# A change to a kernel

A Trainium2 kernel in Tile. Each change is traced through the code before it is run; then its result is given, and at the end why.

## The inputs

From the reference program:

~~~python
kernel_name = 'mk_adj_preln_d2_adj_256_8f8e17'
def setup_inputs(seed: int = 0):
    np.random.seed(seed)
    _w = jnp.asarray
    def _rec_inputs():
        import jax
        import jax.numpy as jnp
        _gk = jax.random.key(seed)
        x = -0.0005207 + 1.001 * jax.random.normal(jax.random.fold_in(_gk, 1), (8, 2048, 256), jnp.float32)
        _w = (1.0 + jnp.arange(2048, dtype=jnp.float32)) ** -0.5
        _w = _w / _w.mean()
        _pij = jnp.clip(0.0078125 * _w[:, None] * _w[None, :], 0.0, 1.0)
        _a = jax.random.uniform(jax.random.fold_in(_gk, 2), (2048, 2048)) < _pij
        adj = _a.astype(jnp.int32)
        return x, adj
    x, adj = _rec_inputs()
    def _L0_gnn_setup():
        import jax, jax.numpy as jnp
        import numpy as np
        import math
        CHUNK = 256
        NUM_HEADS = 4
        EPS = 1e-05
        key = jax.random.key(seed)
        ks = jax.random.split(key, 12)
        B, N, F = (4, 2048, 256)
        x = jax.random.normal(ks[0], (B, N, F), dtype=jnp.float32)
        adj_matrix = jax.random.randint(ks[1], (N, N), 0, 2, dtype=jnp.int32)
        s = 1.0 / math.sqrt(F)
        Wq = jax.random.normal(ks[2], (F, F), dtype=jnp.float32) * s
        bq = jnp.zeros((F,), dtype=jnp.float32)
        Wk = jax.random.normal(ks[3], (F, F), dtype=jnp.float32) * s
        bk = jnp.zeros((F,), dtype=jnp.float32)
        Wv = jax.random.normal(ks[4], (F, F), dtype=jnp.float32) * s
        bv = jnp.zeros((F,), dtype=jnp.float32)
        Wo = jax.random.normal(ks[5], (F, F), dtype=jnp.float32) * s
        bo = jnp.zeros((F,), dtype=jnp.float32)
        gamma = jnp.ones((F,), dtype=jnp.float32)
        beta = jnp.zeros((F,), dtype=jnp.float32)
        return {'x': x, 'adj_matrix': adj_matrix, 'Wq': Wq, 'bq': bq, 'Wk': Wk, 'bk': bk, 'Wv': Wv, 'bv': bv, 'Wo': Wo, 'bo': bo, 'gamma': gamma, 'beta': beta}
    _L0_gnn_all = _L0_gnn_setup()
    _L0_gnn_in = {k: v for k, v in _L0_gnn_all.items() if k in ('Wq', 'bq', 'Wk', 'bk', 'Wv', 'bv', 'Wo', 'bo', 'gamma', 'beta', )}
    del _L0_gnn_all
    def _L1_gnn_setup():
        import jax, jax.numpy as jnp
        import numpy as np
        IN_F = 256
        OUT_F = 256
        ALPHA = 0.01
        NEG_INF = -1000000000.0
        key = jax.random.key(seed)
        k_inp, k_adj, k_W, k_a = jax.random.split(key, 4)
        inp = jax.random.normal(k_inp, (8, 2048, IN_F), dtype=jnp.float32)
        adj = jax.random.randint(k_adj, (2048, 2048), 0, 2, dtype=jnp.int32)
        gain = 1.414
        lim_W = gain * np.sqrt(6.0 / (IN_F + OUT_F))
        W = jax.random.uniform(k_W, (IN_F, OUT_F), minval=-lim_W, maxval=lim_W, dtype=jnp.float32)
        lim_a = gain * np.sqrt(6.0 / (2 * OUT_F + 1))
        a = jax.random.uniform(k_a, (2 * OUT_F, 1), minval=-lim_a, maxval=lim_a, dtype=jnp.float32)
        return {'inp': inp, 'adj': adj, 'W': W, 'a': a}
    _L1_gnn_all = _L1_gnn_setup()
    _L1_gnn_in = {k: v for k, v in _L1_gnn_all.items() if k in ('W', 'a', )}
    del _L1_gnn_all
    return {
        "x": x,
        "adj": adj,
        "L0_gnn_Wq": _L0_gnn_in["Wq"],
        "L0_gnn_bq": _L0_gnn_in["bq"],
        "L0_gnn_Wk": _L0_gnn_in["Wk"],
        "L0_gnn_bk": _L0_gnn_in["bk"],
        "L0_gnn_Wv": _L0_gnn_in["Wv"],
        "L0_gnn_bv": _L0_gnn_in["bv"],
        "L0_gnn_Wo": _L0_gnn_in["Wo"],
        "L0_gnn_bo": _L0_gnn_in["bo"],
        "L0_gnn_gamma": _L0_gnn_in["gamma"],
        "L0_gnn_beta": _L0_gnn_in["beta"],
        "L1_gnn_W": _L1_gnn_in["W"],
        "L1_gnn_a": _L1_gnn_in["a"],
    }
~~~

## The kernel

This version passes the check below.

~~~python
from contextlib import ExitStack
import concourse.bass as bass
import concourse.tile as tile
from concourse import mybir
from concourse.masks import make_identity
from concourse._compat import with_exitstack
F32 = mybir.dt.float32
BF16 = mybir.dt.bfloat16
I32 = mybir.dt.int32
I8 = mybir.dt.int8
AF = mybir.ActivationFunctionType
ALU = mybir.AluOpType
AX = mybir.AxisListType
PSUM = bass.MemoryType.PSUM
P = 128
EPS = 1e-5
HEADS = 4
CHUNK = 256
CLIP = 10.0
SLOPE = 0.01
SHIFT = 30.0
@with_exitstack
def gnn_two_layers(
    ctx: ExitStack,
    tc: tile.TileContext,
    x: bass.AP,
    adj: bass.AP,
    wq: bass.AP,
    bq: bass.AP,
    wk: bass.AP,
    bk: bass.AP,
    wv: bass.AP,
    bv: bass.AP,
    wo: bass.AP,
    bo: bass.AP,
    gamma: bass.AP,
    beta: bass.AP,
    w1: bass.AP,
    a1: bass.AP,
    out: bass.AP,
):
    nc = tc.nc
    B, N, F = x.shape
    FC = F // P
    DH = F // HEADS
    NP = HEADS // 2
    NT = N // P
    NB = 512
    TB = NB // P
    NNB = N // NB
    NCH = N // CHUNK
    KT = CHUNK // P
    SC = float(DH) ** 0.5
    assert F == 256 and DH == 64 and N % NB == 0 and KT == 2
    const = ctx.enter_context(tc.tile_pool(name="const", bufs=1))
    xpool = ctx.enter_context(tc.tile_pool(name="xpool", bufs=2))
    small = ctx.enter_context(tc.tile_pool(name="small", bufs=4))
    ps = ctx.enter_context(tc.tile_pool(name="ps", bufs=2, space=PSUM))
    def ps_s():
        return ps.tile([P, 2, 512], F32, tag="s", name="ps_s")
    def ps_m():
        return ps.tile([P, 512], F32, tag="m", name="ps_m", bufs=4)
    nc.scalar.preload_act_table_set("natural_log_exp_and_others")
    ident = const.tile([P, P], F32, name="ident")
    make_identity(nc, ident)
    ident_b = const.tile([P, P], BF16, name="ident_b")
    nc.vector.tensor_copy(ident_b, ident)
    neghalf = const.tile([P, TB], F32, name="neghalf")
    nc.gpsimd.memset(neghalf, -0.5)
    negshift = const.tile([P, 1], F32, name="negshift")
    nc.gpsimd.memset(negshift, -SHIFT)
    ones = const.tile([P, DH], F32, name="ones")
    nc.gpsimd.memset(ones, 1.0)
    def row_bcast(pool, src, name):
        t = pool.tile([P, F], F32, name=name)
        nc.sync.dma_start(t, bass.AP(tensor=src.tensor, offset=src.offset, ap=[[0, P], [1, F]]))
        return t
    def column(src, name):
        t = const.tile([P, FC], F32, name=name)
        nc.sync.dma_start(t, src.rearrange("(c p) -> p c", p=P))
        return t
    def load_x(b, nb, tag, bufs):
        t = xpool.tile([P, TB, F], F32, tag=tag, name=tag, bufs=bufs)
        nc.sync.dma_start(t, x[b, nb * NB:(nb + 1) * NB, :].rearrange("(t p) f -> p t f", p=P))
        return t
    bq_c = column(bq, "bq_c")
    bk_c = column(bk, "bk_c")
    bv_r = row_bcast(const, bv, "bv_r")
    wqT = const.tile([P, FC, F], F32, name="wqT")
    wkT = const.tile([P, FC, F], F32, name="wkT")
    wvT = const.tile([P, FC, F], F32, name="wvT")
    woT = const.tile([P, FC, F], F32, name="woT")
    w1s = const.tile([P, FC, F + 2], F32, name="w1s")
    bounds = [const.tile([P, NT, NB], I8, name=f"bound{nb}") for nb in range(NNB)]
    lone = const.tile([P, NT], F32, name="lone")
    g = const.tile([P, NT, F + 1], F32, name="g")
    nc.gpsimd.memset(g[:, :, F:F + 1], 1.0)
    with tc.tile_pool(name="setup", bufs=2) as setup:
        for w, wT in ((wq, wqT), (wk, wkT), (wv, wvT), (wo, woT)):
            raw = setup.tile([P, FC, F], F32, tag="raw", name="raw")
            nc.sync.dma_start(raw, w.rearrange("(c p) f -> p c f", p=P))
            pt = ps_m()
            for di in range(FC):
                for do in range(FC):
                    k = di * FC + do
                    nc.tensor.transpose(pt[:, k * P:(k + 1) * P], raw[:, do, di * P:(di + 1) * P], ident)
            nc.vector.tensor_copy(wT.rearrange("p c f -> p (c f)"), pt)
        for t in range(NT):
            rows = setup.tile([P, N], I32, tag="rows", name="rows", bufs=3)
            nc.sync.dma_start(rows, adj[t * P:(t + 1) * P, :])
            z = setup.tile([P, N], BF16, tag="z", name="z")
            nc.vector.tensor_scalar(z, rows, 0.0, None, op0=ALU.is_equal)
            junk = setup.tile([P, N], BF16, tag="junk", name="junk", bufs=1)
            nc.scalar.activation(junk, z, AF.Copy, accum_out=lone[:, t:t + 1])
            dst = bounds[t // TB]
            for half in range(NT // 8):
                pt = ps.tile([P, 8, P], BF16, tag="m", name="ps_z", bufs=4)
                for k in range(8):
                    m = half * 8 + k
                    nc.tensor.transpose(pt[:, k, :], z[:, m * P:(m + 1) * P], ident_b)
                nc.vector.tensor_scalar(
                    dst[:, half * 8:(half + 1) * 8, (t % TB) * P:(t % TB + 1) * P], pt,
                    -2.0 * CLIP * SC, CLIP * SC, op0=ALU.mult, op1=ALU.add,
                )
        nc.vector.tensor_scalar(lone, lone, float(N), None, op0=ALU.is_equal)
        nc.sync.dma_start(w1s[:, :, 0:F], w1.rearrange("(c p) f -> p c f", p=P))
        for i in range(2):
            a_r = row_bcast(setup, a1[i * F:(i + 1) * F, 0], f"a{i}_r")
            for c in range(FC):
                prod = setup.tile([P, F], F32, tag="prod", name="prod")
                nc.vector.scalar_tensor_tensor(
                    prod, w1s[:, c, 0:F], 1.0, a_r, op0=ALU.mult, op1=ALU.mult,
                    accum_out=w1s[:, c, F + i:F + i + 1],
                )
    work = ctx.enter_context(tc.tile_pool(name="work", bufs=2, reuse_waits="tile"))
    bo_r = row_bcast(const, bo, "bo_r")
    gamma_r = row_bcast(const, gamma, "gamma_r")
    beta_r = row_bcast(const, beta, "beta_r")
    def norm_stats(t4, keep=False):
        stats = small.tile([P, TB, 6], F32, tag="stats", name="stats")
        mv = small.tile([P, TB, 2], F32, tag="mv", name="mv")
        for t in range(TB):
            nc.vector.bn_stats(stats[:, t, :], t4[:, t, :])
            nc.vector.bn_aggr(mv[:, t, :], stats[:, t, :])
        ve = small.tile([P, TB], F32, tag="ve", name="ve")
        nc.vector.tensor_scalar_add(ve, mv[:, :, 1], EPS)
        tag, bufs = ("krn", 2 * NNB) if keep else ("rn", 4)
        rn = small.tile([P, 2, TB], F32, tag=tag, name=tag, bufs=bufs)
        nc.gpsimd.tensor_tensor(rn[:, 0, :], ve, neghalf, op=ALU.pow)
        nc.vector.scalar_tensor_tensor(
            rn[:, 1, :], mv[:, :, 0], -1.0, rn[:, 0, :], op0=ALU.mult, op1=ALU.mult
        )
        return mv, rn
    def norm_relu(dst, src, rn, t):
        nc.scalar.activation(dst, src, AF.Relu, bias=rn[:, 1, t:t + 1], scale=rn[:, 0, t:t + 1])
    def normed_transposed(t4, rn, sums=None):
        hT = work.tile([P, FC, NB], F32, tag="hT", name="hT")
        pts = [ps_m() for _ in range(FC)]
        for t in range(TB):
            hn = work.tile([P, F], F32, tag="hn", name="hn", bufs=3)
            norm_relu(hn, t4[:, t, :], rn, t)
            for c in range(FC):
                nc.tensor.transpose(pts[c][:, t * P:(t + 1) * P], hn[:, c * P:(c + 1) * P], ident)
        if sums is None:
            nc.vector.tensor_copy(hT[:, 0, :], pts[0])
            nc.scalar.activation(hT[:, 1, :], pts[1], AF.Copy)
        else:
            for c in range(FC):
                nc.scalar.activation(hT[:, c, :], pts[c], AF.Copy, accum_out=sums[:, c:c + 1])
        return hT
    def project_qkv(hT, nb, q, k, v):
        cols = slice(nb * NB, (nb + 1) * NB)
        for w, b_c, dst in ((wqT, bq_c, q), (wkT, bk_c, k)):
            for do in range(FC):
                pp = ps_m()
                for di in range(FC):
                    nc.tensor.matmul(
                        pp, w[:, di, do * P:(do + 1) * P], hT[:, di, :], start=di == 0, stop=di == FC - 1
                    )
                nc.scalar.activation(dst[do][:, cols], pp, AF.Identity, bias=b_c[:, do:do + 1])
        for t2 in range(TB // 2):
            pp = ps_m()
            for i in range(2):
                t = 2 * t2 + i
                for di in range(FC):
                    nc.tensor.matmul(
                        pp[:, i * F:(i + 1) * F], hT[:, di, t * P:(t + 1) * P], wvT[:, di, :],
                        start=di == 0, stop=di == FC - 1,
                    )
            t0 = nb * TB + 2 * t2
            nc.vector.tensor_tensor(
                v[:, t0:t0 + 2, :], pp.rearrange("p (i f) -> p i f", i=2),
                bv_r[:, None, :].to_broadcast([P, 2, F]), op=ALU.add,
            )
    def logits(q, k, p, nb, mt):
        s = ps_s()
        for i in range(2):
            nc.tensor.matmul(
                s[:, i, :], k[p][i * DH:(i + 1) * DH, mt * P:(mt + 1) * P],
                q[p][i * DH:(i + 1) * DH, nb * NB:(nb + 1) * NB], start=True, stop=True,
            )
        e = work.tile([P, 2, NB], F32, tag="e", name="e", bufs=6)
        nc.vector.scalar_tensor_tensor(
            e, s, -CLIP * SC, bounds[nb][:, mt, :][:, None, :].to_broadcast([P, 2, NB]),
            op0=ALU.max, op1=ALU.min,
        )
        nc.scalar.activation(e, e, AF.Exp, scale=1.0 / SC)
        return e
    def mix(v, es, ctxT, p, j):
        both = work.tile([P, 2, NB], F32, tag="both", name="both")
        nc.gpsimd.tensor_tensor(both, es[0], es[1], op=ALU.add)
        num = ps_m()
        for kt in range(KT):
            for i in range(2):
                h = 2 * p + i
                nc.tensor.matmul(
                    num[i * DH:(i + 1) * DH, :], v[:, j * KT + kt, h * DH:(h + 1) * DH], es[kt][:, i, :],
                    start=kt == 0, stop=kt == KT - 1,
                )
        total = ps_m()
        for i in range(2):
            nc.tensor.matmul(total[i * DH:(i + 1) * DH, :], ones, both[:, i, :], start=True, stop=True)
        rz = work.tile([P, NB], F32, tag="rz", name="rz")
        nc.scalar.activation(rz, total, AF.Ln)
        nc.scalar.activation(rz, rz, AF.Exp, scale=-1.0)
        if j == 0:
            nc.vector.tensor_tensor(ctxT[:, p, :], num, rz, op=ALU.mult)
        else:
            nc.vector.tensor_tensor(rz, num, rz, op=ALU.mult)
            nc.gpsimd.tensor_tensor(ctxT[:, p, :], ctxT[:, p, :], rz, op=ALU.add)
    def finish_layer0(x4, rn0, ctxT):
        o4 = work.tile([P, TB, F], F32, tag="o4", name="o4", bufs=1)
        for t2 in range(TB // 2):
            pp = ps_m()
            for i in range(2):
                t = 2 * t2 + i
                for c in range(FC):
                    nc.tensor.matmul(
                        pp[:, i * F:(i + 1) * F], ctxT[:, c, t * P:(t + 1) * P], woT[:, c, :],
                        start=c == 0, stop=c == FC - 1,
                    )
            nc.vector.tensor_tensor(
                o4[:, 2 * t2:2 * t2 + 2, :], pp.rearrange("p (i f) -> p i f", i=2),
                bo_r[:, None, :].to_broadcast([P, 2, F]), op=ALU.add,
            )
        for t in range(TB):
            hn = work.tile([P, F], F32, tag="hn", name="hn", bufs=3)
            norm_relu(hn, x4[:, t, :], rn0, t)
            nc.gpsimd.tensor_tensor(o4[:, t, :], o4[:, t, :], hn, op=ALU.add)
        mv, rn = norm_stats(o4)
        for t in range(TB):
            o = o4[:, t, :]
            nc.vector.scalar_tensor_tensor(o, o, mv[:, t, 0:1], gamma_r, op0=ALU.subtract, op1=ALU.mult)
            nc.vector.scalar_tensor_tensor(o, o, rn[:, 0, t:t + 1], beta_r, op0=ALU.mult, op1=ALU.add)
        nc.gpsimd.tensor_tensor(x4, x4, o4, op=ALU.add)
    def start_layer1(x4, nb, sd, sums):
        _, rn = norm_stats(x4)
        hT = normed_transposed(x4, rn, sums[:, nb, :])
        for i in range(TB):
            t = nb * TB + i
            pp = ps_m()[:, 0:F + 2]
            for di in range(FC):
                nc.tensor.matmul(
                    pp, hT[:, di, i * P:(i + 1) * P], w1s[:, di, :], start=di == 0, stop=di == FC - 1
                )
            nc.scalar.activation(g[:, t, 0:F], pp[:, 0:F], AF.Copy)
            nc.vector.tensor_copy(sd[:, :, t], pp[:, F:F + 2])
    def layer1(b, xs, sd, sums):
        hsum = small.tile([P, FC], F32, tag="hsum", name="hsum")
        nc.vector.tensor_reduce(hsum, sums.rearrange("p n c -> p c n"), AX.X, ALU.add)
        pm = ps_m()[:, 0:F]
        for c in range(FC):
            nc.tensor.matmul(
                pm, hsum[:, c:c + 1].to_broadcast([P, P]), w1s[:, c, 0:F], start=c == 0, stop=c == FC - 1
            )
        mean = work.tile([P, F], F32, tag="mean", name="mean", bufs=1)
        nc.scalar.activation(mean, pm, AF.Relu, scale=1.0 / N)
        cd = small.tile([P, 2, NT], F32, tag="cd", name="cd", bufs=2)
        nc.scalar.activation(cd[:, 0, :], sd[:, 1, :], AF.Exp)
        nc.scalar.activation(cd[:, 1, :], sd[:, 1, :], AF.Exp, scale=SLOPE, bias=negshift)
        src = work.tile([P, N], F32, tag="src", name="src", bufs=1)
        for c4 in range(NNB):
            pt = ps_m()
            for i in range(TB):
                t = TB * c4 + i
                nc.tensor.transpose(
                    pt[:, i * P:(i + 1) * P], sd[:, 0, t:t + 1].to_broadcast([P, P]), ident
                )
            nc.scalar.activation(
                src[:, c4 * NB:(c4 + 1) * NB], pt, AF.Exp, scale=1.0 - SLOPE, bias=negshift
            )
        for nb in range(NNB):
            if nb % 2 == 0:
                accs = [a[:, i, :] for a in (ps_s(), ps_s()) for i in range(2)]
            else:
                accs = [ps_m() for _ in range(TB)]
            for j2 in range(NT // 2):
                w = work.tile([P, 2, NB], F32, tag="e", name="w", bufs=6)
                for i in range(2):
                    j = 2 * j2 + i
                    nc.vector.tensor_scalar(
                        w[:, i, :], src[:, nb * NB:(nb + 1) * NB], cd[:, 0, j:j + 1], cd[:, 1, j:j + 1],
                        op0=ALU.mult, op1=ALU.max,
                    )
                nc.vector.scalar_tensor_tensor(
                    w, bounds[nb][:, 2 * j2:2 * j2 + 2, :], 0.0, w, op0=ALU.is_gt, op1=ALU.mult
                )
                for i in range(2):
                    j = 2 * j2 + i
                    for t in range(TB):
                        nc.tensor.matmul(
                            accs[t][:, 0:F + 1], w[:, i, t * P:(t + 1) * P], g[:, j, :],
                            start=j == 0, stop=j == NT - 1,
                        )
            x4 = xs[nb]
            for t in range(TB):
                acc = accs[t]
                rz = small.tile([P, 1], F32, tag="rz1", name="rz1")
                nc.vector.tensor_scalar(rz, acc[:, F:F + 1], 1e-37, None, op0=ALU.max)
                nc.vector.reciprocal(rz, rz)
                r = work.tile([P, F], F32, tag="r", name="r", bufs=2)
                nc.scalar.activation(r, acc[:, 0:F], AF.Relu, scale=rz)
                nc.vector.scalar_tensor_tensor(
                    r, mean, lone[:, nb * TB + t:nb * TB + t + 1], r, op0=ALU.mult, op1=ALU.add
                )
                nc.gpsimd.tensor_tensor(x4[:, t, :], x4[:, t, :], r, op=ALU.add)
            nc.sync.dma_start(out[b, nb * NB:(nb + 1) * NB, :].rearrange("(t p) f -> p t f", p=P), x4)
    def project(b):
        q = [work.tile([P, N], F32, tag=f"q{i}", name=f"q{i}", bufs=1) for i in range(NP)]
        k = [work.tile([P, N], F32, tag=f"k{i}", name=f"k{i}", bufs=1) for i in range(NP)]
        v = work.tile([P, NT, F], F32, tag="v", name="v", bufs=1)
        rns = []
        for nb in range(NNB):
            x4 = load_x(b, nb, "xp", 2)
            _, rn = norm_stats(x4, keep=True)
            project_qkv(normed_transposed(x4, rn), nb, q, k, v)
            rns.append(rn)
        return q, k, v, rns
    qkv = project(0)
    for b in range(B):
        q, k, v, rns = qkv
        sd = small.tile([P, 2, NT], F32, tag="sd", name="sd", bufs=2)
        sums = small.tile([P, NNB, FC], F32, tag="sums", name="sums", bufs=2)
        xs = []
        for nb in range(NNB):
            ctxT = work.tile([P, NP, NB], F32, tag="ctx", name="ctxT")
            ahead = None
            for p in range(NP):
                for j in range(NCH):
                    es = [logits(q, k, p, nb, j * KT + kt) for kt in range(KT)]
                    if ahead is not None:
                        mix(v, ahead[2], ctxT, *ahead[:2])
                    ahead = (p, j, es)
            mix(v, ahead[2], ctxT, *ahead[:2])
            xs.append(load_x(b, nb, "x", NNB))
            finish_layer0(xs[nb], rns[nb], ctxT)
            start_layer1(xs[nb], nb, sd, sums)
        if b + 1 < B:
            qkv = project(b + 1)
        layer1(b, xs, sd, sums)
_INS = [
    "x", "adj", "L0_gnn_Wq", "L0_gnn_bq", "L0_gnn_Wk", "L0_gnn_bk", "L0_gnn_Wv", "L0_gnn_bv",
    "L0_gnn_Wo", "L0_gnn_bo", "L0_gnn_gamma", "L0_gnn_beta", "L1_gnn_W", "L1_gnn_a",
]
def kernel(**inputs):
    import numpy as _np
    import concourse.bacc as _bacc
    import concourse.tile as _tile
    from concourse import mybir as _mybir
    from concourse.bass_utils import run_bass_kernel_spmd as _run
    nc = _bacc.Bacc("TRN2", target_bir_lowering=False, num_devices=1)
    arrays, args = {}, []
    for name in _INS:
        a = _np.ascontiguousarray(inputs[name])
        arrays[f"in_{name}_dram"] = a
        args.append(nc.dram_tensor(f"in_{name}_dram", a.shape, _mybir.dt.from_np(a.dtype), kind="ExternalInput").ap())
    shape = tuple(arrays["in_x_dram"].shape)
    args.append(nc.dram_tensor("out_0_dram", shape, F32, kind="ExternalOutput").ap())
    with _tile.TileContext(nc) as tc:
        gnn_two_layers(tc, *args)
    r = _run(nc, [arrays], core_ids=[0])
    return r.results[0]["out_0_dram"]
~~~

## The check

Each version is built for the chip and then run in the instruction-level simulator with its race detector on. The run must end, and the outputs must be finite and agree with the reference within bounds. A version can fail by a data race, a semaphore race, a deadlock, NaN or inf, wrong values, a read of memory that it has not written, or a refusal by the build. The simulator fills memory that was never written with NaN and refuses most reads of bytes that still belong to an earlier tile. Tile gives a tile its slot at its first write; tiles of one tag take their slots in the order in which the code first writes them, while other ready work may be reordered; a deadlock over slots is found when the kernel is built.

## Change 1, to the kernel above

~~~diff
--- before.py
+++ after.py
@@ -136,102 +136,167 @@
     bo_r = row_bcast(const, bo, "bo_r")
     gamma_r = row_bcast(const, gamma, "gamma_r")
     beta_r = row_bcast(const, beta, "beta_r")
-    def norm_stats(t4, keep=False):
-        stats = small.tile([P, TB, 6], F32, tag="stats", name="stats")
-        mv = small.tile([P, TB, 2], F32, tag="mv", name="mv")
-        for t in range(TB):
-            nc.vector.bn_stats(stats[:, t, :], t4[:, t, :])
-            nc.vector.bn_aggr(mv[:, t, :], stats[:, t, :])
+    def norm_stats(t4, mv, tiles):
+        for t in tiles:
+            stats = small.tile([P, 6], F32, tag="stats", name="stats")
+            nc.vector.bn_stats(stats, t4[:, t, :])
+            nc.vector.bn_aggr(mv[:, t, :], stats)
+    def norm_power(mv, rn):
         ve = small.tile([P, TB], F32, tag="ve", name="ve")
         nc.vector.tensor_scalar_add(ve, mv[:, :, 1], EPS)
-        tag, bufs = ("krn", 2 * NNB) if keep else ("rn", 4)
-        rn = small.tile([P, 2, TB], F32, tag=tag, name=tag, bufs=bufs)
         nc.gpsimd.tensor_tensor(rn[:, 0, :], ve, neghalf, op=ALU.pow)
+    def norm_shift(mv, rn):
         nc.vector.scalar_tensor_tensor(
             rn[:, 1, :], mv[:, :, 0], -1.0, rn[:, 0, :], op0=ALU.mult, op1=ALU.mult
         )
+    def norm_tiles(tag, bufs):
+        mv = small.tile([P, TB, 2], F32, tag="mv", name="mv")
+        rn = small.tile([P, 2, TB], F32, tag=tag, name=tag, bufs=bufs)
         return mv, rn
-    def norm_relu(dst, src, rn, t):
-        nc.scalar.activation(dst, src, AF.Relu, bias=rn[:, 1, t:t + 1], scale=rn[:, 0, t:t + 1])
-    def normed_transposed(t4, rn, sums=None):
-        hT = work.tile([P, FC, NB], F32, tag="hT", name="hT")
-        pts = [ps_m() for _ in range(FC)]
+    def normed(t4, rn, t2):
+        hn = work.tile([P, 2, F], F32, tag="hn", name="hn", bufs=3)
+        for i in range(2):
+            t = 2 * t2 + i
+            nc.scalar.activation(
+                hn[:, i, :], t4[:, t, :], AF.Relu, bias=rn[:, 1, t:t + 1], scale=rn[:, 0, t:t + 1]
+            )
+        return hn
+    def transposed(hns, c):
+        pt = ps_m()
         for t in range(TB):
-            hn = work.tile([P, F], F32, tag="hn", name="hn", bufs=3)
-            norm_relu(hn, t4[:, t, :], rn, t)
+            nc.tensor.transpose(pt[:, t * P:(t + 1) * P], hns[t // 2][:, t % 2, c * P:(c + 1) * P], ident)
+        return pt
+    class Projection:
+        def __init__(self, b):
+            self.b = b
+            self.q = self.k = self.v = None
+            self.x, self.mv, self.rn, self.hns, self.hT = {}, {}, {}, {}, {}
+        def load(self, nb):
+            self.x[nb] = load_x(self.b, nb, "xp", 2)
+            self.mv[nb], self.rn[nb] = norm_tiles("krn", 2 * NNB)
+        def stats(self, nb, tiles):
+            norm_stats(self.x[nb], self.mv[nb], tiles)
+            if tiles[-1] == TB - 1:
+                norm_power(self.mv[nb], self.rn[nb])
+        def shift(self, nb):
+            norm_shift(self.mv[nb], self.rn[nb])
+        def norm(self, nb, t2):
+            self.hns.setdefault(nb, []).append(normed(self.x[nb], self.rn[nb], t2))
+        def turn(self, nb, c):
+            if c == 0:
+                self.hT[nb] = work.tile([P, FC, NB], F32, tag="hT", name="hT")
+            pt = transposed(self.hns[nb], c)
+            if c == 0:
+                nc.vector.tensor_copy(self.hT[nb][:, 0, :], pt)
+            else:
+                nc.scalar.activation(self.hT[nb][:, 1, :], pt, AF.Copy)
+        def tiles(self):
+            self.q = [work.tile([P, N], F32, tag=f"q{i}", name=f"q{i}", bufs=1) for i in range(NP)]
+            self.k = [work.tile([P, N], F32, tag=f"k{i}", name=f"k{i}", bufs=1) for i in range(NP)]
+        def qk(self, nb):
+            cols = slice(nb * NB, (nb + 1) * NB)
+            for w, b_c, dst in ((wqT, bq_c, self.q), (wkT, bk_c, self.k)):
+                for do in range(FC):
+                    pp = ps_m()
+                    for di in range(FC):
+                        nc.tensor.matmul(
+                            pp, w[:, di, do * P:(do + 1) * P], self.hT[nb][:, di, :],
+                            start=di == 0, stop=di == FC - 1,
+                        )
+                    nc.scalar.activation(dst[do][:, cols], pp, AF.Identity, bias=b_c[:, do:do + 1])
+        def values(self, nb):
+            if self.v is None:
+                self.v = work.tile([P, NT, F], F32, tag="v", name="v", bufs=1)
+            for t2 in range(TB // 2):
+                pp = ps_m()
+                for i in range(2):
+                    t = 2 * t2 + i
+                    for di in range(FC):
+                        nc.tensor.matmul(
+                            pp[:, i * F:(i + 1) * F], self.hT[nb][:, di, t * P:(t + 1) * P], wvT[:, di, :],
+                            start=di == 0, stop=di == FC - 1,
+                        )
+                t0 = nb * TB + 2 * t2
+                nc.vector.tensor_tensor(
+                    self.v[:, t0:t0 + 2, :], pp.rearrange("p (i f) -> p i f", i=2),
+                    bv_r[:, None, :].to_broadcast([P, 2, F]), op=ALU.add,
+                )
+        def ready(self, nb):
+            self.load(nb)
+            self.stats(nb, range(TB))
+            self.shift(nb)
+            for t2 in range(TB // 2):
+                self.norm(nb, t2)
             for c in range(FC):
-                nc.tensor.transpose(pts[c][:, t * P:(t + 1) * P], hn[:, c * P:(c + 1) * P], ident)
-        if sums is None:
-            nc.vector.tensor_copy(hT[:, 0, :], pts[0])
-            nc.scalar.activation(hT[:, 1, :], pts[1], AF.Copy)
-        else:
-            for c in range(FC):
-                nc.scalar.activation(hT[:, c, :], pts[c], AF.Copy, accum_out=sums[:, c:c + 1])
-        return hT
-    def project_qkv(hT, nb, q, k, v):
-        cols = slice(nb * NB, (nb + 1) * NB)
-        for w, b_c, dst in ((wqT, bq_c, q), (wkT, bk_c, k)):
-            for do in range(FC):
-                pp = ps_m()
-                for di in range(FC):
+                self.turn(nb, c)
+    class Attention:
+        STEPS = [(nb, p, j) for nb in range(NNB) for p in range(NP) for j in range(NCH)]
+        def __init__(self, proj):
+            self.q, self.k, self.v = proj.q, proj.k, proj.v
+            self.es, self.both, self.num, self.rz, self.ctxT = {}, {}, {}, {}, {}
+        def front(self, n):
+            nb, p, j = self.STEPS[n]
+            ss = []
+            for kt in range(KT):
+                mt = j * KT + kt
+                s = ps_s()
+                for i in range(2):
                     nc.tensor.matmul(
-                        pp, w[:, di, do * P:(do + 1) * P], hT[:, di, :], start=di == 0, stop=di == FC - 1
+                        s[:, i, :], self.k[p][i * DH:(i + 1) * DH, mt * P:(mt + 1) * P],
+                        self.q[p][i * DH:(i + 1) * DH, nb * NB:(nb + 1) * NB], start=True, stop=True,
                     )
-                nc.scalar.activation(dst[do][:, cols], pp, AF.Identity, bias=b_c[:, do:do + 1])
-        for t2 in range(TB // 2):
-            pp = ps_m()
+                ss.append(s)
+            es = self.es[n] = []
+            for kt in range(KT):
+                mt = j * KT + kt
+                e = work.tile([P, 2, NB], F32, tag="e", name="e", bufs=6)
+                nc.vector.scalar_tensor_tensor(
+                    e, ss[kt], -CLIP * SC, bounds[nb][:, mt, :][:, None, :].to_broadcast([P, 2, NB]),
+                    op0=ALU.max, op1=ALU.min,
+                )
+                nc.scalar.activation(e, e, AF.Exp, scale=1.0 / SC)
+                es.append(e)
+            both = self.both[n] = work.tile([P, 2, NB], F32, tag="both", name="both")
+            nc.gpsimd.tensor_tensor(both, es[0], es[1], op=ALU.add)
+        def back(self, n):
+            nb, p, j = self.STEPS[n]
+            es, both = self.es.pop(n), self.both.pop(n)
+            num = self.num[n] = ps_m()
+            for kt in range(KT):
+                for i in range(2):
+                    h = 2 * p + i
+                    nc.tensor.matmul(
+                        num[i * DH:(i + 1) * DH, :], self.v[:, j * KT + kt, h * DH:(h + 1) * DH],
+                        es[kt][:, i, :], start=kt == 0, stop=kt == KT - 1,
+                    )
+            total = ps_m()
             for i in range(2):
-                t = 2 * t2 + i
-                for di in range(FC):
-                    nc.tensor.matmul(
-                        pp[:, i * F:(i + 1) * F], hT[:, di, t * P:(t + 1) * P], wvT[:, di, :],
-                        start=di == 0, stop=di == FC - 1,
-                    )
-            t0 = nb * TB + 2 * t2
-            nc.vector.tensor_tensor(
-                v[:, t0:t0 + 2, :], pp.rearrange("p (i f) -> p i f", i=2),
-                bv_r[:, None, :].to_broadcast([P, 2, F]), op=ALU.add,
-            )
-    def logits(q, k, p, nb, mt):
-        s = ps_s()
-        for i in range(2):
-            nc.tensor.matmul(
-                s[:, i, :], k[p][i * DH:(i + 1) * DH, mt * P:(mt + 1) * P],
-                q[p][i * DH:(i + 1) * DH, nb * NB:(nb + 1) * NB], start=True, stop=True,
-            )
-        e = work.tile([P, 2, NB], F32, tag="e", name="e", bufs=6)
-        nc.vector.scalar_tensor_tensor(
-            e, s, -CLIP * SC, bounds[nb][:, mt, :][:, None, :].to_broadcast([P, 2, NB]),
-            op0=ALU.max, op1=ALU.min,
-        )
-        nc.scalar.activation(e, e, AF.Exp, scale=1.0 / SC)
-        return e
-    def mix(v, es, ctxT, p, j):
-        both = work.tile([P, 2, NB], F32, tag="both", name="both")
-        nc.gpsimd.tensor_tensor(both, es[0], es[1], op=ALU.add)
-        num = ps_m()
-        for kt in range(KT):
-            for i in range(2):
-                h = 2 * p + i
-                nc.tensor.matmul(
-                    num[i * DH:(i + 1) * DH, :], v[:, j * KT + kt, h * DH:(h + 1) * DH], es[kt][:, i, :],
-                    start=kt == 0, stop=kt == KT - 1,
-                )
-        total = ps_m()
-        for i in range(2):
-            nc.tensor.matmul(total[i * DH:(i + 1) * DH, :], ones, both[:, i, :], start=True, stop=True)
-        rz = work.tile([P, NB], F32, tag="rz", name="rz")
-        nc.scalar.activation(rz, total, AF.Ln)
-        nc.scalar.activation(rz, rz, AF.Exp, scale=-1.0)
-        if j == 0:
-            nc.vector.tensor_tensor(ctxT[:, p, :], num, rz, op=ALU.mult)
-        else:
-            nc.vector.tensor_tensor(rz, num, rz, op=ALU.mult)
-            nc.gpsimd.tensor_tensor(ctxT[:, p, :], ctxT[:, p, :], rz, op=ALU.add)
-    def finish_layer0(x4, rn0, ctxT):
-        o4 = work.tile([P, TB, F], F32, tag="o4", name="o4", bufs=1)
-        for t2 in range(TB // 2):
-            pp = ps_m()
+                nc.tensor.matmul(total[i * DH:(i + 1) * DH, :], ones, both[:, i, :], start=True, stop=True)
+            rz = self.rz[n] = work.tile([P, NB], F32, tag="rz", name="rz", bufs=3)
+            nc.scalar.activation(rz, total, AF.Ln)
+            nc.scalar.activation(rz, rz, AF.Exp, scale=-1.0)
+        def close(self, n):
+            nb, p, j = self.STEPS[n]
+            num, rz = self.num.pop(n), self.rz.pop(n)
+            if (p, j) == (0, 0):
+                self.ctxT[nb] = work.tile([P, NP, NB], F32, tag="ctx", name="ctxT")
+            dst = self.ctxT[nb][:, p, :]
+            if j == 0:
+                nc.vector.tensor_tensor(dst, num, rz, op=ALU.mult)
+            else:
+                nc.vector.tensor_tensor(rz, num, rz, op=ALU.mult)
+                nc.gpsimd.tensor_tensor(dst, dst, rz, op=ALU.add)
+    class Between:
+        def __init__(self, nb, proj, attention, sd, sums):
+            self.nb, self.proj, self.attention, self.sd, self.sums = nb, proj, attention, sd, sums
+            self.hn0, self.pp, self.hns = {}, {}, []
+        def load(self):
+            self.x4 = load_x(self.proj.b, self.nb, "x", NNB)
+        def residual(self, t2):
+            self.hn0[t2] = normed(self.x4, self.proj.rn[self.nb], t2)
+        def output(self, t2):
+            ctxT = self.attention.ctxT[self.nb]
+            pp = self.pp[t2] = ps_m()
             for i in range(2):
                 t = 2 * t2 + i
                 for c in range(FC):
@@ -239,125 +304,273 @@
                         pp[:, i * F:(i + 1) * F], ctxT[:, c, t * P:(t + 1) * P], woT[:, c, :],
                         start=c == 0, stop=c == FC - 1,
                     )
+        def take(self, t2):
+            if t2 == 0:
+                self.o4 = work.tile([P, TB, F], F32, tag="o4", name="o4", bufs=1)
+                self.mv, self.rn = norm_tiles("rn", 4)
             nc.vector.tensor_tensor(
-                o4[:, 2 * t2:2 * t2 + 2, :], pp.rearrange("p (i f) -> p i f", i=2),
-                bo_r[:, None, :].to_broadcast([P, 2, F]), op=ALU.add,
+                self.o4[:, 2 * t2:2 * t2 + 2, :], self.pp[t2].rearrange("p (i f) -> p i f", i=2),
+                self.hn0[t2], op=ALU.add,
             )
-        for t in range(TB):
-            hn = work.tile([P, F], F32, tag="hn", name="hn", bufs=3)
-            norm_relu(hn, x4[:, t, :], rn0, t)
-            nc.gpsimd.tensor_tensor(o4[:, t, :], o4[:, t, :], hn, op=ALU.add)
-        mv, rn = norm_stats(o4)
-        for t in range(TB):
-            o = o4[:, t, :]
-            nc.vector.scalar_tensor_tensor(o, o, mv[:, t, 0:1], gamma_r, op0=ALU.subtract, op1=ALU.mult)
-            nc.vector.scalar_tensor_tensor(o, o, rn[:, 0, t:t + 1], beta_r, op0=ALU.mult, op1=ALU.add)
-        nc.gpsimd.tensor_tensor(x4, x4, o4, op=ALU.add)
-    def start_layer1(x4, nb, sd, sums):
-        _, rn = norm_stats(x4)
-        hT = normed_transposed(x4, rn, sums[:, nb, :])
-        for i in range(TB):
-            t = nb * TB + i
-            pp = ps_m()[:, 0:F + 2]
+        def bias(self):
+            nc.vector.tensor_tensor(
+                self.o4, self.o4, bo_r[:, None, :].to_broadcast([P, TB, F]), op=ALU.add
+            )
+        def stats(self, tiles):
+            norm_stats(self.o4, self.mv, tiles)
+            if tiles[-1] == TB - 1:
+                norm_power(self.mv, self.rn)
+        def scaled(self, t):
+            o = self.o4[:, t, :]
+            nc.vector.scalar_tensor_tensor(o, o, self.mv[:, t, 0:1], gamma_r, op0=ALU.subtract, op1=ALU.mult)
+            nc.vector.scalar_tensor_tensor(o, o, self.rn[:, 0, t:t + 1], beta_r, op0=ALU.mult, op1=ALU.add)
+        def add(self, t2):
+            two = slice(2 * t2, 2 * t2 + 2)
+            nc.gpsimd.tensor_tensor(self.x4[:, two, :], self.x4[:, two, :], self.o4[:, two, :], op=ALU.add)
+        def stats1(self, tiles):
+            if tiles[0] == 0:
+                self.mv1, self.rn1 = norm_tiles("rn", 4)
+            norm_stats(self.x4, self.mv1, tiles)
+            if tiles[-1] == TB - 1:
+                norm_power(self.mv1, self.rn1)
+        def shift1(self):
+            norm_shift(self.mv1, self.rn1)
+        def norm1(self, t2):
+            self.hns.append(normed(self.x4, self.rn1, t2))
+        def turn1(self, c):
+            self.pt = transposed(self.hns, c)
+        def keep1(self, c):
+            if c == 0:
+                self.hT = work.tile([P, FC, NB], F32, tag="hT", name="hT")
+            nc.scalar.activation(
+                self.hT[:, c, :], self.pt, AF.Copy, accum_out=self.sums[:, self.nb, c:c + 1]
+            )
+        def values(self, t):
+            pp = self.pp[t] = ps_m()
             for di in range(FC):
                 nc.tensor.matmul(
-                    pp, hT[:, di, i * P:(i + 1) * P], w1s[:, di, :], start=di == 0, stop=di == FC - 1
-                )
-            nc.scalar.activation(g[:, t, 0:F], pp[:, 0:F], AF.Copy)
-            nc.vector.tensor_copy(sd[:, :, t], pp[:, F:F + 2])
-    def layer1(b, xs, sd, sums):
-        hsum = small.tile([P, FC], F32, tag="hsum", name="hsum")
-        nc.vector.tensor_reduce(hsum, sums.rearrange("p n c -> p c n"), AX.X, ALU.add)
-        pm = ps_m()[:, 0:F]
-        for c in range(FC):
-            nc.tensor.matmul(
-                pm, hsum[:, c:c + 1].to_broadcast([P, P]), w1s[:, c, 0:F], start=c == 0, stop=c == FC - 1
+                    pp[:, 0:F + 2], self.hT[:, di, t * P:(t + 1) * P], w1s[:, di, :],
+                    start=di == 0, stop=di == FC - 1,
+                )
+        def keep(self, t):
+            pp = self.pp[t]
+            at = self.nb * TB + t
+            nc.scalar.activation(g[:, at, 0:F], pp[:, 0:F], AF.Copy)
+            nc.vector.tensor_copy(self.sd[:, :, at], pp[:, F:F + 2])
+        def beside(self):
+            return {
+                0: [self.load],
+                2: [lambda: self.residual(0), lambda: self.output(0)],
+                3: [lambda: self.take(0), lambda: self.residual(1), lambda: self.output(1)],
+                4: [lambda: self.take(1), self.bias],
+                5: [lambda: self.stats(range(0, 2))],
+                6: [lambda: self.stats(range(2, 4))],
+                7: [lambda: self.scaled(0), lambda: self.scaled(1), lambda: self.add(0)],
+                8: [lambda: self.scaled(2), lambda: self.scaled(3), lambda: self.add(1)],
+                9: [lambda: self.stats1(range(0, 2))],
+                10: [lambda: self.stats1(range(2, 4))],
+                11: [self.shift1, lambda: self.norm1(0), lambda: self.norm1(1)],
+                12: [lambda: self.turn1(0)],
+                13: [lambda: self.keep1(0), lambda: self.turn1(1)],
+                14: [lambda: self.keep1(1), lambda: self.values(0)],
+                15: [lambda: self.keep(0), lambda: self.values(1)],
+                16: [lambda: self.keep(1), lambda: self.values(2)],
+                17: [lambda: self.keep(2), lambda: self.values(3)],
+                18: [lambda: self.keep(3)],
+            }
+    class Layer1:
+        def __init__(self, b, xs, sd, sums):
+            self.b, self.xs, self.sd, self.sums = b, xs, sd, sums
+            self.src = {}
+        def mean(self):
+            hsum = small.tile([P, FC], F32, tag="hsum", name="hsum")
+            nc.vector.tensor_reduce(hsum, self.sums.rearrange("p n c -> p c n"), AX.X, ALU.add)
+            pm = ps_m()[:, 0:F]
+            for c in range(FC):
+                nc.tensor.matmul(
+                    pm, hsum[:, c:c + 1].to_broadcast([P, P]), w1s[:, c, 0:F], start=c == 0, stop=c == FC - 1
+                )
+            self.average = work.tile([P, F], F32, tag="mean", name="mean", bufs=1)
+            nc.scalar.activation(self.average, pm, AF.Relu, scale=1.0 / N)
+        def targets(self):
+            self.cd = small.tile([P, 2, NT], F32, tag="cd", name="cd", bufs=2)
+            nc.scalar.activation(self.cd[:, 0, :], self.sd[:, 1, :], AF.Exp)
+            nc.scalar.activation(self.cd[:, 1, :], self.sd[:, 1, :], AF.Exp, scale=SLOPE, bias=negshift)
+        def sources(self, nb):
+            pt = ps_m() if nb < 2 or nb % 2 else ps_s()[:, 0, :]
+            for i in range(TB):
+                t = TB * nb + i
+                nc.tensor.transpose(
+                    pt[:, i * P:(i + 1) * P], self.sd[:, 0, t:t + 1].to_broadcast([P, P]), ident
+                )
+            self.src[nb] = work.tile([P, NB], F32, tag="src", name="src")
+            nc.scalar.activation(self.src[nb], pt, AF.Exp, scale=1.0 - SLOPE, bias=negshift)
+        def weights(self, nb, j2):
+            w = work.tile([P, 2, NB], F32, tag="e", name="w", bufs=6)
+            for i in range(2):
+                j = 2 * j2 + i
+                nc.vector.tensor_scalar(
+                    w[:, i, :], self.src[nb], self.cd[:, 0, j:j + 1], self.cd[:, 1, j:j + 1],
+                    op0=ALU.mult, op1=ALU.max,
+                )
+            nc.vector.scalar_tensor_tensor(
+                w, bounds[nb][:, 2 * j2:2 * j2 + 2, :], 0.0, w, op0=ALU.is_gt, op1=ALU.mult
             )
-        mean = work.tile([P, F], F32, tag="mean", name="mean", bufs=1)
-        nc.scalar.activation(mean, pm, AF.Relu, scale=1.0 / N)
-        cd = small.tile([P, 2, NT], F32, tag="cd", name="cd", bufs=2)
-        nc.scalar.activation(cd[:, 0, :], sd[:, 1, :], AF.Exp)
-        nc.scalar.activation(cd[:, 1, :], sd[:, 1, :], AF.Exp, scale=SLOPE, bias=negshift)
-        src = work.tile([P, N], F32, tag="src", name="src", bufs=1)
-        for c4 in range(NNB):
-            pt = ps_m()
-            for i in range(TB):
-                t = TB * c4 + i
-                nc.tensor.transpose(
-                    pt[:, i * P:(i + 1) * P], sd[:, 0, t:t + 1].to_broadcast([P, P]), ident
-                )
-            nc.scalar.activation(
-                src[:, c4 * NB:(c4 + 1) * NB], pt, AF.Exp, scale=1.0 - SLOPE, bias=negshift
-            )
-        for nb in range(NNB):
+            return w
+        def accumulators(self, nb):
             if nb % 2 == 0:
-                accs = [a[:, i, :] for a in (ps_s(), ps_s()) for i in range(2)]
-            else:
-                accs = [ps_m() for _ in range(TB)]
-            for j2 in range(NT // 2):
-                w = work.tile([P, 2, NB], F32, tag="e", name="w", bufs=6)
-                for i in range(2):
-                    j = 2 * j2 + i
-                    nc.vector.tensor_scalar(
-                        w[:, i, :], src[:, nb * NB:(nb + 1) * NB], cd[:, 0, j:j + 1], cd[:, 1, j:j + 1],
-                        op0=ALU.mult, op1=ALU.max,
+                return [a[:, i, :] for a in (ps_s(), ps_s()) for i in range(2)]
+            return [ps_m() for _ in range(TB)]
+        def products(self, accs, w, j2):
+            for i in range(2):
+                j = 2 * j2 + i
+                for t in range(TB):
+                    nc.tensor.matmul(
+                        accs[t][:, 0:F + 1], w[:, i, t * P:(t + 1) * P], g[:, j, :],
+                        start=j == 0, stop=j == NT - 1,
                     )
-                nc.vector.scalar_tensor_tensor(
-                    w, bounds[nb][:, 2 * j2:2 * j2 + 2, :], 0.0, w, op0=ALU.is_gt, op1=ALU.mult
-                )
-                for i in range(2):
-                    j = 2 * j2 + i
-                    for t in range(TB):
-                        nc.tensor.matmul(
-                            accs[t][:, 0:F + 1], w[:, i, t * P:(t + 1) * P], g[:, j, :],
-                            start=j == 0, stop=j == NT - 1,
-                        )
-            x4 = xs[nb]
+        def finish(self, nb, accs):
+            x4 = self.xs[nb]
             for t in range(TB):
                 acc = accs[t]
                 rz = small.tile([P, 1], F32, tag="rz1", name="rz1")
                 nc.vector.tensor_scalar(rz, acc[:, F:F + 1], 1e-37, None, op0=ALU.max)
                 nc.vector.reciprocal(rz, rz)
-                r = work.tile([P, F], F32, tag="r", name="r", bufs=2)
+                r = work.tile([P, F], F32, tag="r", name="r")
                 nc.scalar.activation(r, acc[:, 0:F], AF.Relu, scale=rz)
                 nc.vector.scalar_tensor_tensor(
-                    r, mean, lone[:, nb * TB + t:nb * TB + t + 1], r, op0=ALU.mult, op1=ALU.add
+                    r, self.average, lone[:, nb * TB + t:nb * TB + t + 1], r, op0=ALU.mult, op1=ALU.add
                 )
                 nc.gpsimd.tensor_tensor(x4[:, t, :], x4[:, t, :], r, op=ALU.add)
-            nc.sync.dma_start(out[b, nb * NB:(nb + 1) * NB, :].rearrange("(t p) f -> p t f", p=P), x4)
-    def project(b):
-        q = [work.tile([P, N], F32, tag=f"q{i}", name=f"q{i}", bufs=1) for i in range(NP)]
-        k = [work.tile([P, N], F32, tag=f"k{i}", name=f"k{i}", bufs=1) for i in range(NP)]
-        v = work.tile([P, NT, F], F32, tag="v", name="v", bufs=1)
-        rns = []
-        for nb in range(NNB):
-            x4 = load_x(b, nb, "xp", 2)
-            _, rn = norm_stats(x4, keep=True)
-            project_qkv(normed_transposed(x4, rn), nb, q, k, v)
-            rns.append(rn)
-        return q, k, v, rns
-    qkv = project(0)
+            nc.sync.dma_start(out[self.b, nb * NB:(nb + 1) * NB, :].rearrange("(t p) f -> p t f", p=P), x4)
+    E = mybir.EngineType
+    ctx.enter_context(tc.manual_schedule(engines={E.PE, E.DVE, E.Activation, E.Pool}))
+    STEPS = len(Attention.STEPS)
+    PER = STEPS // NNB
+    proj = Projection(0)
+    proj.tiles()
+    for nb in range(NNB):
+        proj.ready(nb)
+        proj.qk(nb)
+        proj.values(nb)
+    att = Attention(proj)
+    att.front(0)
     for b in range(B):
-        q, k, v, rns = qkv
         sd = small.tile([P, 2, NT], F32, tag="sd", name="sd", bufs=2)
         sums = small.tile([P, NNB, FC], F32, tag="sums", name="sums", bufs=2)
-        xs = []
-        for nb in range(NNB):
-            ctxT = work.tile([P, NP, NB], F32, tag="ctx", name="ctxT")
-            ahead = None
-            for p in range(NP):
-                for j in range(NCH):
-                    es = [logits(q, k, p, nb, j * KT + kt) for kt in range(KT)]
-                    if ahead is not None:
-                        mix(v, ahead[2], ctxT, *ahead[:2])
-                    ahead = (p, j, es)
-            mix(v, ahead[2], ctxT, *ahead[:2])
-            xs.append(load_x(b, nb, "x", NNB))
-            finish_layer0(xs[nb], rns[nb], ctxT)
-            start_layer1(xs[nb], nb, sd, sums)
-        if b + 1 < B:
-            qkv = project(b + 1)
-        layer1(b, xs, sd, sums)
+        blocks = [Between(nb, proj, att, sd, sums) for nb in range(NNB)]
+        todo = {}
+        for nb in range(NNB - 1):
+            for at, work_ in blocks[nb].beside().items():
+                todo.setdefault((nb + 1) * PER + at, []).extend(work_)
+        last = blocks[NNB - 1]
+        todo.setdefault(STEPS - 4, []).append(last.load)
+        ahead = Projection(b + 1) if b + 1 < B else None
+        if ahead:
+            todo.setdefault(STEPS - 10, []).append(lambda: ahead.load(0))
+            todo.setdefault(STEPS - 8, []).append(lambda: ahead.stats(0, range(0, 2)))
+            todo.setdefault(STEPS - 7, []).append(lambda: ahead.stats(0, range(2, 4)))
+            todo.setdefault(STEPS - 6, []).extend([lambda: ahead.shift(0), lambda: ahead.norm(0, 0)])
+            todo.setdefault(STEPS - 5, []).extend([lambda: ahead.norm(0, 1), lambda: ahead.load(1)])
+            todo.setdefault(STEPS - 4, []).append(lambda: ahead.turn(0, 0))
+            todo.setdefault(STEPS - 3, []).append(lambda: ahead.turn(0, 1))
+            todo.setdefault(STEPS - 2, []).append(lambda: ahead.stats(1, range(0, 2)))
+            todo.setdefault(STEPS - 1, []).append(lambda: ahead.stats(1, range(2, 4)))
+        for n in range(1, STEPS + 1):
+            if n < STEPS:
+                att.front(n)
+            att.back(n - 1)
+            if n >= 2:
+                att.close(n - 2)
+            for do in todo.get(n, ()):
+                do()
+        for n in range(STEPS + 1, STEPS + 3):
+            for do in todo.get(n, ()):
+                do()
+        last.residual(0)
+        last.residual(1)
+        att.close(STEPS - 1)
+        if ahead:
+            ahead.tiles()
+            ahead.qk(0)
+            ahead.shift(1)
+            ahead.norm(1, 0)
+            ahead.norm(1, 1)
+        last.output(0)
+        last.output(1)
+        last.take(0)
+        last.take(1)
+        last.bias()
+        last.stats(range(TB))
+        if ahead:
+            ahead.values(0)
+            ahead.turn(1, 0)
+            ahead.turn(1, 1)
+        for t in range(TB):
+            last.scaled(t)
+            if t % 2:
+                last.add(t // 2)
+        if ahead:
+            ahead.load(2)
+            ahead.qk(1)
+            ahead.stats(2, range(TB))
+            ahead.values(1)
+        last.stats1(range(TB))
+        last.shift1()
+        if ahead:
+            ahead.shift(2)
+            ahead.norm(2, 0)
+            ahead.norm(2, 1)
+            ahead.turn(2, 0)
+            ahead.turn(2, 1)
+            ahead.load(3)
+            ahead.stats(3, range(TB))
+            ahead.qk(2)
+        last.norm1(0)
+        last.norm1(1)
+        if ahead:
+            ahead.values(2)
+        last.turn1(0)
+        last.keep1(0)
+        last.turn1(1)
+        last.keep1(1)
+        if ahead:
+            ahead.shift(3)
+            ahead.norm(3, 0)
+            ahead.norm(3, 1)
+            ahead.turn(3, 0)
+            ahead.turn(3, 1)
+        for t in range(TB):
+            last.values(t)
+            last.keep(t)
+        one = Layer1(b, [blk.x4 for blk in blocks], sd, sums)
+        if ahead:
+            ahead.qk(3)
+        one.targets()
+        one.sources(0)
+        one.sources(1)
+        if ahead:
+            ahead.values(3)
+        one.mean()
+        pieces = [(nb, j2) for nb in range(NNB) for j2 in range(NT // 2)]
+        ws, accs, done = {}, {}, None
+        for i in range(2):
+            ws[i] = one.weights(*pieces[i])
+        for i, (nb, j2) in enumerate(pieces):
+            if i + 2 < len(pieces):
+                ws[i + 2] = one.weights(*pieces[i + 2])
+            if j2 == 0:
+                accs[nb] = one.accumulators(nb)
+            if j2 == 2 and nb + 1 < NNB and nb + 1 not in one.src:
+                one.sources(nb + 1)
+            one.products(accs[nb], ws.pop(i), j2)
+            if j2 == 1 and nb > 0:
+                one.finish(nb - 1, accs.pop(nb - 1))
+            if ahead and i == len(pieces) - 3:
+                proj = ahead
+                att = Attention(proj)
+                att.front(0)
+        one.finish(NNB - 1, accs.pop(NNB - 1))
 _INS = [
     "x", "adj", "L0_gnn_Wq", "L0_gnn_bq", "L0_gnn_Wk", "L0_gnn_bk", "L0_gnn_Wv", "L0_gnn_bv",
     "L0_gnn_Wo", "L0_gnn_bo", "L0_gnn_gamma", "L0_gnn_beta", "L1_gnn_W", "L1_gnn_a",
~~~

### Trace

1. The hunks, in the diff's order.
 - `norm_stats` is split into `norm_stats`, `norm_power`, `norm_shift`, `norm_tiles`. Tags `stats` (now [P, 6]), `ve`, `mv`, `rn`, `krn`.
 - `normed` writes `hn` as [P, 2, F], `bufs=3`: two row tiles per slot. `transposed` reads two such tiles into one `m` bank.
 - `Projection` holds load, stats, shift, norm, turn, qk, values; tags `xp`, `hT`, `q*`, `k*`, `v`.
 - `Attention` splits each step into front, back, close; tags `s`, `e`, `both`, `m`, `rz` (bufs 3), `ctx`.
 - `Between` spreads the end of layer 0 and the start of layer 1 over steps 0 to 18 of the next block; tags `x`, `hn`, `o4`, `m`, `hT`.
 - `Layer1` splits `src` into two [P, NB] slots and interleaves weights, products and finish.
 - The driver adds `tc.manual_schedule(engines={E.PE, E.DVE, E.Activation, E.Pool})` and the `todo` table.

2. Constants. N = 2048, NB = 512, NNB = 4, TB = 4, NP = 2, NCH = 8. `Attention.STEPS` has 4·2·8 = 64 entries, so STEPS = 64 and PER = 16. Block nb's entry `at` lands on n = 16(nb+1) + at. With B = 8, `ahead` exists for b = 0.

3. PSUM. `s` takes 2 slots of 2 banks and `m` takes 4 slots of 1 bank, 8 banks in all. Can a spread step need a fifth `m` slot? A middle trip is n = 33 (block 1, at = 1): `back(32)` allocates num(32) and total(32) while num(31) is live, 3 slots; `close(31)` then frees num(31). At n = 32 + 1 no `pp` of block 1 is live, but block 0 at = 17 has pp(2) live from n = 32, so the peak is 4 before `close` and `keep(2)`. `values(3)` follows those. Four slots suffice there.

4. `s` slots. `front(n)` first allocates two `s` tiles, then reads both on the Vector engine. The previous front's readers were issued earlier, so the slots come free. The `e` tag has 6 slots: front(n) makes two while step n-1's two live until `back(n-1)`. That is 4 live.

5. First trips of `hn`. `ready(nb)` writes two tiles, `turn(nb, 0)` and `turn(nb, 1)` read both, and the next `ready` takes the third slot and then a released one. The release of the earlier tiles was issued on PE before anything reads the new ones. In a middle block (block 0), n = 18 and 19 write the residual tiles, read by `take(0)` at n = 19 and `take(1)` at n = 20. `norm1(0)` and `norm1(1)` at n = 27 write two, read by `turn1(0)` at 28 and `turn1(1)` at 29. At most two are live.

6. The last trip differs, because `ahead` also uses `hn`. Block 2's entries are at 48 + at. Its residual tiles (n = 50, 51) are consumed by n = 52. Then:
 - n = 58: `ahead.shift(0), ahead.norm(0, 0)` writes tile A.
 - n = 59: block 2's at = 11 is in the list first: `self.shift1, norm1(0), norm1(1)` writes tiles B and C. Then `ahead.norm(0, 1)` writes tile D, the fourth.
 Does one of A, B, C end its life before D must be written?

7. Readers of each tile, from `transposed(hns, c)`, which loops t = 0..3 over `hns[t // 2]`:
 - A (t = 0, 1) and D (t = 2, 3) are read by `ahead.turn(0, 0)` at STEPS-4 = 60 and `ahead.turn(0, 1)` at STEPS-3 = 61.
 - B and C are read by block 2's `turn1(0)` at 48+12 = 60 and `turn1(1)` at 48+13 = 61.
 So none of A, B, C has its last reader before n = 61.

8. The order on PE. At n = 60 the list is block 2's `turn1(0)`, `last.load`, then `ahead.turn(0, 0)`, which reads D at t = 2, 3. At n = 61 it is `keep1(0)`, `turn1(1)`, then `ahead.turn(0, 1)`. Both the last reads of B and C and the last read of A stand behind the D-reading transposes of n = 60.

9. Could PE move `turn1(1)` ahead? The added line names PE, DVE, Activation and Pool for manual scheduling, and the whole software pipeline is hand-placed around that, so those engines follow the written order. The Trainium skill's TensorE page states that matmuls start and complete in program order, and the only pull-ahead is of weight loads, so the hardware does not undo that order. A transpose is such a matmul.

10. The cycle. Writing D on ScalarE needs a slot of A, B or C. The earliest release among them needs `turn1(1)` or `ahead.turn(0, 1)` on PE. Those stand behind `ahead.turn(0, 0)`, which waits for D. ScalarE also holds `keep1(0)` behind D. With three slots and four overlapping lives nothing breaks the loop.

11. Does `reuse_waits="tile"` on the pool help? It concerns which accesses a new tenant waits for when its pool lies on the bytes of released pools. D covers every byte of a slot, and even the last readers of any one tenant alone lie past n = 60, so even a narrower wait would not open it.

12. Remaining places. `krn` has 8 slots: 4 current and 4 of the next batch. `xp` has 2: load(1) at n = 59 sits beside load(0), and `load(2)` comes after `norm(1, 1)`. In `Layer1`, `src` for nb+1 is written at j2 = 2, after block nb-1's weights have been issued. `bias` after `take` adds the same terms in another association, a rounding matter. `normed` writes both halves before any read. None of these comes before step 10.

13. Weighing. The data flow looks sound. The `hn` count at n = 59 of the first batch fails on every run under in-order engines, and a slot deadlock is found at build, before any value is computed. What remains uncertain is whether manual scheduling truly holds PE to the written order. The forecast is a deadlock over the three `hn` slots.

Verdict before the run: it deadlocks (chance of passing: 5 in 100).

### Result

The version deadlocked.

~~~text
DeadlockException: Deadlock detected!
Tile x_4267 (needed by I-4268, InstDMACopy from kernel.py::84) is waiting for a slot of tag 'x' (without tag= or offset=, a tile's tag is its name) of pool 'xpool' (bufs=4); all of that tag's slots are held by x_1294, x_1824, x_2361, x_2799.
Tile xp_3053 (needed by I-3054, InstDMACopy from kernel.py::84) is waiting for a slot of tag 'xp' (without tag= or offset=, a tile's tag is its name) of pool 'xpool' (bufs=2); all of that tag's slots are held by xp_2569, xp_2763.
Tile hn_2760 (needed by I-2761, InstActivation from kernel.py::160) is waiting for a slot of tag 'hn' (without tag= or offset=, a tile's tag is its name) of pool 'work' (bufs=3); all of that tag's slots are held by hn_2723, hn_2754, hn_2757.
If the tiles on a line above must be live at the same time, raise bufs= for their tag or give some of them another tag.
  line 592, in kernel: with _tile.TileContext(nc) as tc:
~~~

## Trying a fix

Steps 6 to 10 found it: hn_2760 is D, and hn_2723, hn_2754, hn_2757 are A, B, C; the x and xp lines follow from the stall. D must follow turn1(1). After the loop, norm(1, 1) is likewise a fourth hn before take(0); it moves too.

~~~diff
--- before.py
+++ after.py
@@ -472,8 +472,7 @@
             todo.setdefault(STEPS - 7, []).append(lambda: ahead.stats(0, range(2, 4)))
             todo.setdefault(STEPS - 6, []).extend([lambda: ahead.shift(0), lambda: ahead.norm(0, 0)])
-            todo.setdefault(STEPS - 5, []).extend([lambda: ahead.norm(0, 1), lambda: ahead.load(1)])
-            todo.setdefault(STEPS - 4, []).append(lambda: ahead.turn(0, 0))
-            todo.setdefault(STEPS - 3, []).append(lambda: ahead.turn(0, 1))
-            todo.setdefault(STEPS - 2, []).append(lambda: ahead.stats(1, range(0, 2)))
+            todo.setdefault(STEPS - 5, []).append(lambda: ahead.load(1))
+            todo.setdefault(STEPS - 3, []).extend([lambda: ahead.norm(0, 1), lambda: ahead.turn(0, 0)])
+            todo.setdefault(STEPS - 2, []).extend([lambda: ahead.turn(0, 1), lambda: ahead.stats(1, range(0, 2))])
             todo.setdefault(STEPS - 1, []).append(lambda: ahead.stats(1, range(2, 4)))
         for n in range(1, STEPS + 1):
@@ -496,5 +495,4 @@
             ahead.shift(1)
             ahead.norm(1, 0)
-            ahead.norm(1, 1)
         last.output(0)
         last.output(1)
@@ -504,4 +502,5 @@
         last.stats(range(TB))
         if ahead:
+            ahead.norm(1, 1)
             ahead.values(0)
             ahead.turn(1, 0)
~~~

At n = 61 the transposes of turn1(1) free B and C before D is written, and turn(0, 1) at n = 62 frees A and D before the last residuals. After the loop at most three hn tiles overlap. No slot is added, so the SBUF total stays. The moved transposes keep m within four slots and hT within two. A fault elsewhere, hidden by the early deadlock, remains the main risk. Chance of passing: 83 in 100.

The patched version passed the check.

The pass confirms the first hunk's order; the patched version was not run on a chip. It cures the fault but gives up the step between `norm(0, 1)` and `turn(0, 0)`. "D must follow turn1(1)" is too strong: both `ahead` norms and turns placed before n = 59 would also do. "likewise" overstates the tail, where no cycle closes: the cure does not need the move of `norm(1, 1)`. That move passes no other ScalarE instruction, so it changes no engine's written order, and no run tested it alone.

## Why change 1 failed

The rule comes from the message and the code: a tile can never get a slot when the last reader of every holder stands, in fixed engine order and directly or through what it waits for, behind the waiting tile's write or one of its readers. Before the change each `hn` held one row tile, and the code issued its readers before the next `hn` was written, so a holder could always be released.

On a chip. The build stops while the instructions are being ordered, so no program exists and nothing reaches a chip.

The trace in hindsight. The forecast was right, and steps 6 to 10 decided it. The deadlock, and the pass once the order was changed, bear out step 9's reading, which step 13 left uncertain, that manual scheduling holds PE to the written order. Steps 8 and 9 rested on a guess about `manual_schedule`, and step 11 on a reading of `reuse_waits`. Step 1 gives steps 0 to 18 to the next block, but a block has 16 steps, so the entries 16 to 18 fall after it.

Step 12 left out the tail, where `last.residual(0)`, `last.residual(1)`, `ahead.norm(1, 0)` and `ahead.norm(1, 1)` also want four `hn` slots. In the order of change 1 that wait ends by itself: `last.output(0)` on PE and `last.take(0)` on the Vector engine are issued before `ahead.turn(1, 0)`, the first to read what `ahead.norm(1, 1)` writes.

To carry over. When two hand-placed pipelines share a tag under a manual schedule, merge their step tables into one list per engine where they overlap. For each write beyond the slot count, check that some holder's last reader can run without anything that needs the new tile and without anything that stands behind its write on the writing engine.
